# A change to a kernel

A Trainium2 kernel in raw Bass. Each change is traced through the code before it is run; then its result is given, and at the end why.

## The inputs

From the reference program:

~~~python
kernel_name = 'mk_gnn_resnorm_d2_gnn_r32_1b0e1d'
~~~

The reference program's inputs, by name, type and shape:

~~~text
x: float32 [3125, 128]
src: int32 [53125]
dst: int32 [53125]
edge_type_3: int32 [53125]
edge_weight: float32 [53125]
L0_gnn_W_self1: float32 [128, 150]
L0_gnn_W_neigh1: float32 [128, 150]
L0_gnn_b1: float32 [150]
L0_gnn_W_self2: float32 [150, 128]
L0_gnn_W_neigh2: float32 [150, 128]
L0_gnn_b2: float32 [128]
L1_gnn_W: float32 [3, 128, 128]
L1_gnn_gamma: float32 [128]
L1_gnn_beta: float32 [128]
L1_gnn_running_mean: float32 [128]
L1_gnn_running_var: float32 [128]
~~~

## The kernel

This version passes the check below. Parts that the changes do not touch are left out, as marked.

~~~python
from contextlib import ExitStack
import numpy as np
import concourse.bass as bass
from concourse import mybir
F32 = mybir.dt.float32
F16 = mybir.dt.float16
BF16 = mybir.dt.bfloat16
I32 = mybir.dt.int32
ALU = mybir.AluOpType
ACT = mybir.ActivationFunctionType
AX = mybir.AxisListType
P = 125
SLOTS = 5
BANK = 512
ROUND = 12582912.0
J = 19
JP = 20
WINDOW_SHARES = (9, 18)
DEPTH = 4
TYPE_STEP = 128
WEIGHT_SCALE = 64.0
BUILD_BANKS = 3
LAG = 2
RANKS = 128
X_LIMIT, WEIGHT_LIMIT, BIAS_LIMIT, EDGE_LIMIT = 32.0, 0.2, 16.0, 500.0
LOW = 2048.0
def gnn_block(nc, x, edges, ew, w_self1, w_neigh1, b1, w_self2, w_neigh2, b2,
              w_rel, gamma, beta, run_mean, run_var, out):
    E = edges.shape[1]
    src, dst, etype = (edges[k, 0:E] for k in range(3))
    N, F = x.shape
    H = w_self1.shape[1]
    R = w_rel.shape[0]
    LISTS = edges.shape[0]
    GATHERED, HIGH, LOWER, FULL, DENSE = (k * BANK for k in (3, 4, 5, 6, 7))
    TILES, CHUNKS = N // P, E // P
    H2 = H - F
    TRIPS = CHUNKS // SLOTS
    DTRIPS = TILES // SLOTS
    ACC = TILES * F
    BANKS = -(-ACC // BANK)
    WINDOW = P * J
    COLS = TILES * J
    KEYS = TILES + 1
    BUCKETS = KEYS * TILES
    HALF = BUCKETS // 2
    RING = KEYS // 2
    PAIRS = TILES // 2
    XW = 2 * F + 2
    FIELDS = 4
    SLOT_WORDS = (P * KEYS + TILES * FIELDS * KEYS) // 2
    SPLIT = (14, KEYS - 14)
    GROUPS = -(-TILES // 4)
# ... lines 54 to 56 left out
    with ExitStack() as ctx:
        def sb(name, shape, dt=F32):
            return ctx.enter_context(nc.sbuf_tensor(name, shape, dt))
        def sem(name):
            return ctx.enter_context(nc.semaphore(name))
        def sems(name, n=SLOTS):
            return [sem(f"{name}{k}") for k in range(n)]
# ... lines 64 to 68 left out
                def cut(shape, dt=F32):
                    n = 1
                    for d in shape[1:]:
                        n *= d
                    words = -(-n * mybir.dt.size(dt) // 4)
                    assert at[0] + words <= size // 4, (name, shape)
                    ap = whole[0:shape[0], at[0]:at[0] + words]
                    at[0] += words
                    if dt != F32:
                        ap = ap.bitcast(dt)
                    ap = ap[:, 0:n]
                    if len(shape) == 3:
                        ap = ap.rearrange("p (a b) -> p a b", b=shape[2])
                    if len(shape) == 4:
                        ap = ap.rearrange("p (a b c) -> p a b c", b=shape[2], c=shape[3])
                    return ap
                return cut
            return cutter
        g_table = nc.dram_tensor("g_table", (N, F), F32).ap()
        y_table = nc.dram_tensor("y_table", (R * N, F), F32).ap()
        rows_dram = nc.dram_tensor("rows_dram", (P, COLS), I32).ap()
        slots_dram = nc.dram_tensor("slots_dram", (RANKS, SLOT_WORDS), F32).ap()
        scales_dram = nc.dram_tensor("scales_dram", (P, 2 * COLS), F32).ap()
        ps = ctx.enter_context(nc.psum_tensor("ps", [128, 8 * BANK], F32))
        acc = ps
        DEG = BANKS * BANK
        x_sb = sb("x_sb", [P, TILES, F])
        w1s = sb("w1s", [F, H])
        w1n = sb("w1n", [F, H])
        w2 = sb("w2", [F, 2 * F])
        w2t = sb("w2t", [H2, 2 * F])
        b1a = sb("b1a", [F, 1])
        b1b = sb("b1b", [H2, 1])
        b2r = sb("b2r", [P, F])
        ident = sb("ident", [128, 128])
        eps = sb("eps", [128, 1])
# ... lines 105 to 111 left out
        mv = sb("mv", [P, SLOTS, 2])
        rstd = sb("rstd", [P, SLOTS])
        big = region("big", TILES * N * 2)
# ... lines 115 to 120 left out
        cut = big()
# ... lines 122 to 125 left out
        win_w = cut([P, TILES, J])
        bucket = cut([P, KEYS, COLS], F16)
        before = cut([P, KEYS, COLS], F16)
        rank_iota = cut([P, RANKS, JP], F16)
        rank_hot = cut([P, SLOTS, RANKS * JP], F16)
        rank = cut([P, TILES, JP], F16)
        values = cut([P, FIELDS, COLS], F16)
# ... lines 133 to 137 left out
        outside_h = cut([128, 16], F16)
        ones_all = cut([128, 1], F16)
        flag_row = cut([1, 2, HALF])
        outside = cut([128, 16])
        src_n, dst_n, src_hi, src_lo, dst_hi, dst_lo, tile_of, is_in, is_self, typ_n, is_r1 = (
            cut([P, COLS]) for _ in range(11))
        rel_row = cut([P, COLS], I32)
        cut = pairs()
        src_hot = [cut([RANKS, P * w], BF16) for w in SPLIT]
        dst_hot = [cut([RANKS, P * w], BF16) for w in SPLIT]
        cut = slots()
# ... lines 149 to 154 left out
        cut = slots()
# ... lines 156 to 160 left out
        cut = features()
# ... lines 162 to 164 left out
        cut = big()
        x1hl = cut([P, TILES, 2 * F], F16)
        rows_in = cut([P, COLS], I32)
# ... lines 168 to 170 left out
        FREED = -(-(TILES * F + 3 * COLS + SLOT_WORDS + 4 * F) * 4 // (N * 2))
# ... lines 172 to 174 left out
        idx_t = cut([P, 2, J], I32)
# ... lines 176 to 178 left out
        z_t = cut([P, 2, F])
        result = cut([P, TILES, F])
# ... lines 181 to 185 left out
        x1_self = cut([P, 2, F])
# ... lines 187 to 190 left out
        cut = big()
# ... lines 192 to 200 left out
        cut = slots()
# ... lines 202 to 204 left out
        cut = features()
        g_g_sb = cut([P, TILES, F])
        cut = pairs()
# ... lines 208 to 216 left out
        cut = big(2 * TILES * F + 12 * CHUNKS + N + P + SLOTS * (1 + F))
# ... lines 218 to 221 left out
        DST_IN, X_IN, W_IN, WINW_IN = (sem(n) for n in ("DST_IN", "X_IN", "W_IN", "WINW_IN"))
        WIN_IN = sems("WIN_IN", 3)
# ... lines 224 to 227 left out
        limits_checked, limits_summed = sem("limits_checked"), sem("limits_summed")
# ... lines 229 to 275 left out
        idx_ready = sem("idx_ready")
# ... lines 277 to 279 left out
        tile_done = sem("tile_done")
# ... lines 281 to 290 left out
        acc_read = sem("acc_read")
# ... lines 292 to 295 left out
        root3_ready = sem("root3_ready")
        out_ready = sem("out_ready")
# ... lines 298 to 300 left out
        root_inv3 = sem("root_inv3")
# ... lines 302 to 339 left out
        def bank(k, a=0, b=BANK):
            return ps[:, k * BANK + a:k * BANK + b]
        def nth(trip, k):
            return trip * SLOTS + (k + 1 - SLOTS)
        def one(t):
            return bass.ds(t, 1)
        def conv_bank(k, a=0, b=BANK):
            return bank(k + 1, a, b)
        def pipeline(eng, step):
            def trip(i, first=False, last=False):
                for k in range(SLOTS + (DEPTH if last else 0)):
                    back = lambda d, k=k: (i * SLOTS + (k - d), (k - d) % SLOTS, i + (k - d) // SLOTS)
                    has = lambda d, k=k: (not first or k - d >= 0) and (not last or k - d < SLOTS)
                    step(back, has)
            trip(0, first=True)
            with eng.Fori(1, DTRIPS - 1) as i:
                trip(i)
            trip(DTRIPS - 1, last=True)
        def previous_use(b, ring):
            return b - ring + 1 if b >= ring else max(c for c in range(KEYS) if c % ring == b) - KEYS + 1
        def window_loads(eng, queue, first, end):
            eng.wait_ge(starts_ready, 1)
            with eng.Fori(first, end) as t:
                start = eng.value_load(start_i[0:1, one(t)], min_val=0, max_val=E - WINDOW)
                eng.dma_start(win[:, :, bass.ds(t * J, J)],
                              edges[:, bass.ds(start, WINDOW)].rearrange("a (p j) -> p a j", j=J)).then_inc(WIN_IN[queue], 16)
        @block.sync
        def _(sp):
            sp.dma_start(dst_all, dst.rearrange("(p c) -> p c", p=P)).then_inc(DST_IN, 16)
            sp.dma_start(x_sb[:], x.rearrange("(t p) f -> p t f", p=P)).then_inc(X_IN, 16)
            window_loads(sp, 0, 0, WINDOW_SHARES[0])
            sp.dma_start(w1s[:], w_self1).then_inc(W_IN, 16)
            sp.dma_start(w1n[:], w_neigh1).then_inc(W_IN, 16)
            sp.dma_start(w2[:, 0:F], w_neigh2[0:F, :]).then_inc(W_IN, 16)
            sp.dma_start(w2[:, F:2 * F], w_self2[0:F, :]).then_inc(W_IN, 16)
            sp.dma_start(w2t[:, 0:F], w_neigh2[F:H, :]).then_inc(W_IN, 16)
            sp.dma_start(w2t[:, F:2 * F], w_self2[F:H, :]).then_inc(W_IN, 16)
            sp.dma_start(b1a[:], b1[0:F].rearrange("(p a) -> p a", a=1)).then_inc(W_IN, 16)
            sp.dma_start(b1b[:], b1[F:H].rearrange("(p a) -> p a", a=1)).then_inc(W_IN, 16)
            sp.dma_start(b2r[:], b2.rearrange("(a f) -> a f", a=1).partition_broadcast(P)).then_inc(W_IN, 16)
            sp.wait_ge(flag_ready, 1)
            fits = sp.value_load(flag_i[0:1, 0:1], min_val=0, max_val=1)
            with sp.If(fits):
                sp.wait_ge(numbers_ready, 1)
                sp.dma_start(rows_dram, rel_row).then_inc(rows_saved, 16)
                sp.dma_start(scales_dram[:, 0:COLS], dst_lo).then_inc(rows_saved, 16)
                sp.dma_start(scales_dram[:, COLS:2 * COLS], src_n).then_inc(rows_saved, 16)
                sp.wait_ge(sorted_kept, nth(DTRIPS + 1, SLOTS - 1))
                sp.wait_ge(ident_made, 4)
# ... lines 389 to 392 left out
                def store_rows(i):
                    for k in range(SLOTS):
                        sp.wait_ge(y_kept, nth(i + 2, k))
                        sp.dma_start(
                            y_table.rearrange("(r n) f -> n r f", r=R)[bass.ds((i * SLOTS + k) * P, P), :, :],
                            y_slot[:, k, :].rearrange("p (r f) -> p r f", r=R)).then_inc(y_stored[k], 16)
# ... lines 399 to 439 left out
        def _(pool):
            def iota(out_ap, pattern, base=0):
                return nc.gpsimd.iota(out_ap, pattern=pattern, base=base, channel_multiplier=0,
                                      allow_small_or_imprecise_dtypes=True)
# ... lines 444 to 470 left out
            with pool.If(fits):
# ... lines 472 to 474 left out
                for k in range(SLOTS):
                    pool.wait_ge(y_stored[k], 16 * DTRIPS)
                def gather(q, u, fresh):
                    pool.wait_ge(idx_ready, q + 1)
                    if not fresh:
                        pool.wait_ge(tile_done, q - 1)
                    pool.sem_inc(issued, 1)
                    for j in range(J):
                        pool.indirect_dma_start(
                            out=feat_t[:, u, j * F:(j + 1) * F], out_offset=None, in_=y_table,
                            in_offset=bass.IndirectOffsetOnAxis(ap=idx_t[:, u, j:j + 1], axis=0)).then_inc(landed[u], 16)
                for q in range(2):
                    gather(q, q, True)
                with pool.Fori(1, PAIRS // 2) as i:
                    for u in range(2):
                        gather(i * 2 + u, u, False)
            with pool.Else():
                nc.gpsimd.iota(g_node_iota[:], pattern=[[1, N]], base=0, channel_multiplier=0,
                               allow_small_or_imprecise_dtypes=True).then_inc(any_const_made, 1)
                nc.gpsimd.memset(g_zeros[:], 0.0).then_inc(any_const_made, 1)
                for layer, table in enumerate((x, g_table, y_table)):
# ... lines 496 to 501 left out
                    with pool.Fori(layer * TRIPS, (layer + 1) * TRIPS) as i:
                        for k in range(SLOTS):
# ... lines 504 to 506 left out
                            pool.indirect_dma_start(
                                out=g_feat[:, k, :], out_offset=None, in_=table,
                                in_offset=bass.IndirectOffsetOnAxis(ap=g_idx[:, k:k + 1], axis=0)).then_inc(any_landed[k], 16)
        @block.scalar
        def _(act):
            act.wait_ge(X_IN, 16)
            act.wait_ge(consts, 1)
            nc.scalar.activation(xhl[:, :, 0:F], x_sb[:], ACT.Copy).then_inc(high_ready, 1)
            window_loads(act, 1, WINDOW_SHARES[0], WINDOW_SHARES[1])
            act.wait_ge(flag_ready, 1)
            fits = act.value_load(flag_i[0:1, 0:1], min_val=0, max_val=1)
            with act.If(fits):
# ... lines 519 to 562 left out
                act.wait_ge(wr_turned, R)
                copy(wrT, ps[:, 7 * BANK:7 * BANK + R * F]).then_inc(wr_kept, 1)
                def second_conv(back, has):
                    if has(0):
                        t, k, _ = back(0)
                        act.wait_ge(var2_ready, t + 1)
                        nc.scalar.activation(rstd[:, k:k + 1], mv[:, k, 1:2], ACT.Sqrt, bias=eps[0:P, :]).then_inc(root2_ready, 1)
                    if has(2):
                        t, k, _ = back(2)
                        act.wait_ge(x1_ready, t + 1)
                        copy(x_sb[:, one(t), :].rearrange("p a f -> p (a f)"), row_x[0:P, k, :])
                        copy(x1hl[:, one(t), 0:F].rearrange("p a f -> p (a f)"), row_x[0:P, k, :]).then_inc(x1_kept, 1)
                        act.wait_ge(turned2, t + 1)
                        copy(cols[:, k, 0:P], conv_bank(k, 384, 384 + P)).then_inc(cols2_ready, 1)
                    if has(3):
                        t, k, i = back(3)
                        act.wait_ge(y_ready, t + (SLOTS + 1))
                        if not isinstance(i, int) or i > 0:
                            act.wait_ge(y_stored[k], 16 * i)
                        copy(y_slot[:, k, :], conv_bank(k, 0, R * F)[0:P, :]).then_inc(y_kept, 1)
                pipeline(act, second_conv)
                act.wait_ge(L1_IN, 16 * 3)
                def feed(q, u, fresh):
                    if not fresh:
                        act.wait_ge(tile_done, q - 1)
                    copy(idx_t[:, u, :], rows_in[:, bass.ds((q * 2 + 1) * J, J)]).then_inc(idx_ready, 1)
                for q in range(2):
                    feed(q, q, True)
                act.wait_ge(BN_IN, 16 * 4)
                nc.scalar.activation(bn_s, bn[:, 3, :], ACT.Sqrt, bias=eps[0:P, :]).then_inc(bn_root, 1)
                def copy_sums(q, fresh):
                    act.wait_ge(block_used, q * KEYS + KEYS)
                    if not fresh:
                        act.wait_ge(dense_done, q)
                    copy(sum_high, ps[:, HIGH:HIGH + 2 * P])
                    nc.scalar.activation(dense_sums[:, 2, :], ps[:, FULL:FULL + P], ACT.Copy, scale=1.0 / WEIGHT_SCALE).then_inc(sums_copied, 1)
                def roots(q):
                    act.wait_ge(var3_ready, q * 2 + 2)
                    nc.scalar.activation(rstd[:, 0:2], mv[:, 0:2, 1], ACT.Sqrt, bias=eps[0:P, :]).then_inc(root3_ready, 1)
                def keep_blocks(q, u, first=False, last=False):
                    if not first:
                        copy_sums(q - 1, first or isinstance(q, int) and q == 1)
                        if not last:
                            feed_next(q, u)
                    copy(x1_self[:, u, :], x_sb[:, one(q * 2), :].rearrange("p a f -> p (a f)")).then_inc(self_copied, 1)
                    for b in range(KEYS):
                        act.wait_ge(block_built, q * KEYS + b + 1)
                        if not (first and b < RING):
                            act.wait_ge(block_used, q * KEYS + previous_use(b, RING))
                        at = b % RING
                        o = b % BUILD_BANKS * BANK
                        copy(a02[:, at, :], ps[0:P, o:o + 2 * P])
                        copy(a1[:, at, :], ps[0:P, o + 2 * P:o + 3 * P]).then_inc(block_kept, 1)
                        if b == 17 and not first:
                            roots(q - 1)
                def feed_next(q, u):
                    if not isinstance(q, int) or 1 <= q < PAIRS - 1:
                        feed(q + 1, 1 - u, False)
                keep_blocks(0, 0, first=True)
                with act.Fori(1, PAIRS // 2) as i:
                    for u in (1, 0):
                        keep_blocks(i * 2 - u, u)
                keep_blocks(PAIRS - 1, 1)
                keep_blocks(PAIRS, 0, last=True)
                copy_sums(PAIRS, False)
                act.wait_ge(var3_ready, TILES)
                nc.scalar.activation(rstd[:, 0:1], mv[:, 0, 1:2], ACT.Sqrt, bias=eps[0:P, :]).then_inc(root3_ready, 1)
            with act.Else():
                def feed(layer, rows):
                    with act.Fori(0, TRIPS) as i:
                        for k in range(SLOTS):
                            act.wait_ge(any_chunk_done, nth(i + 1 + TRIPS * layer, k))
                            nc.scalar.copy(g_idx[:, k:k + 1], rows[:, bass.ds(i * SLOTS + k, 1)]).then_inc(any_idx_ready, 1)
                for k in range(SLOTS):
                    act.sem_inc(any_y_kept, 1)
                act.wait_ge(EDGES_IN, 32)
                feed(0, g_src_i)
                act.wait_ge(any_wr_turned, R)
                nc.scalar.copy(g_wrT[:].rearrange("p r f -> p (r f)"), acc[:, DEG:DEG + R * F]).then_inc(any_wr_kept, 1)
                act.wait_ge(X_IN, 16)
                act.wait_ge(W_IN, 16 * 9)
                act.wait_ge(any_mean_ready, 1)
                with act.Fori(0, DTRIPS) as i:
                    for k in range(SLOTS):
                        act.wait_ge(any_turned, nth(i + 1, k))
                        nc.scalar.copy(g_row_x[:, k, :], x_sb[:, bass.ds(i * SLOTS + k, 1), :])
                        nc.scalar.copy(g_row_m[:, k, :], g_mean_sb[:, bass.ds(i * SLOTS + k, 1), :]).then_inc(any_rows_ready, 1)
                    for k in range(SLOTS):
                        act.wait_ge(any_turned, nth(i + 2, k))
# ... lines 652 to 678 left out
        def _(dve):
            V = nc.vector
            steps = [0]
            def step(instruction):
                steps[0] += 1
                instruction.then_inc(dve_step, 1)
                dve.wait_ge(dve_step, steps[0])
# ... lines 686 to 698 left out
            def count_outside(c, checks, limit):
                n, width = checks.shape
                step(V.tensor_scalar(is_out[0:n, 0:width], checks, limit, None, ALU.is_gt, ALU.add,
                                     accum_out=outside[0:n, 2 * c:2 * c + 1]))
                step(V.tensor_scalar(is_out[0:n, 0:width], checks, -limit, None, ALU.is_lt, ALU.add,
                                     accum_out=outside[0:n, 2 * c + 1:2 * c + 2]))
# ... lines 705 to 724 left out
            step(V.tensor_scalar(dst_n, src_hi, -1.0, float(TILES), ALU.mult, ALU.add))
            step(V.tensor_tensor(dst_n, dst_n, is_self, ALU.mult))
            step(V.tensor_tensor(dst_n, dst_n, src_hi, ALU.add))
            step(V.scalar_tensor_tensor(out=dst_n, in0=dst_n, scalar=1.0, in1=is_in, op0=ALU.add, op1=ALU.mult))
            for b in range(KEYS):
                mark = V.tensor_scalar(bucket[:, b, :], dst_n, float(b + 1), None, ALU.is_equal)
            mark.then_inc(buckets_marked, 1)
            dve.wait_ge(W_IN, 16 * 9)
            dve.wait_ge(WINW_IN, 16 * TILES)
            checked = ((w1s[:], WEIGHT_LIMIT), (w1n[:], WEIGHT_LIMIT),
                       (w2[:], WEIGHT_LIMIT), (w2t[:], WEIGHT_LIMIT), (b1a[:], BIAS_LIMIT), (b1b[:], BIAS_LIMIT),
                       (win_w.rearrange("p t j -> p (t j)"), EDGE_LIMIT))
            for c, (checks, limit) in enumerate(checked):
                count_outside(c + 1, checks, limit)
            V.tensor_copy(outside_h, outside).then_inc(limits_checked, 1)
            marks = bucket.rearrange("p b (t j) -> p (b t) j", j=J)
            ahead = before.rearrange("p b (t j) -> p (b t) j", j=J)
            dve.wait_ge(prefixes_counted, 1)
# ... lines 743 to 745 left out
            for j in range(1, J):
                step(V.tensor_tensor(ahead[:, :, j], ahead[:, :, j - 1], marks[:, :, j - 1], ALU.add))
            V.tensor_tensor(before, before, bucket, ALU.mult).then_inc(ranks_parts, 1)
            dve.wait_ge(WINW_IN, 16 * TILES)
            V.scalar_tensor_tensor(out=rel_row, in0=typ_n, scalar=float(N), in1=src_n, op0=ALU.mult, op1=ALU.add)
            V.tensor_scalar(is_r1, typ_n, 1.0, None, ALU.is_equal)
            step(V.scalar_tensor_tensor(out=dst_lo, in0=dst_lo, scalar=1.0, in1=is_in, op0=ALU.add, op1=ALU.mult))
# ... lines 753 to 765 left out
            step(V.tensor_copy(flag_row, ps[0:1, 0:2 * BANK].rearrange("p (b c) -> p b c", b=2)[:, :, 0:HALF]))
            dve.wait_ge(limits_summed, 1)
            step(V.tensor_reduce(flag_f[0:1, 4:5], ps[0:1, 4 * BANK:4 * BANK + 16], AX.X, ALU.add))
            V.tensor_scalar(flag_f[0:1, 4:5], flag_f[0:1, 4:5], 0.5, None, ALU.is_lt)
# ... lines 770 to 777 left out
            with dve.If(fits):
# ... lines 779 to 849 left out
                def first_conv(back, has):
                    if has(1):
                        mean(*back(1)[0:2])
                    if has(4):
                        self_part(*back(4)[0:2])
# ... lines 855 to 857 left out
                def second_conv(back, has):
# ... lines 859 to 878 left out
                    if has(1):
                        t, k, _ = back(1)
                        dve.wait_ge(root2_ready, t + 1)
                        V.reciprocal(rstd[:, k:k + 1], rstd[:, k:k + 1]).then_inc(root_inv, 1)
                        dve.wait_ge(root_inv, t + 1)
                        dve.wait_ge(y_ready, t + 1)
# ... lines 885 to 899 left out
                def one_hots(q, h, fresh=False):
                    w, at = SPLIT[h], h * SPLIT[0]
                    if not fresh:
                        dve.wait_ge(block_built, q * KEYS + (at + w - KEYS))
                    t = one(q * 2)
                    hot = lambda v: hots[h][:, v, :].rearrange("p (n b) -> p n b", b=w)
                    col = lambda f: records[:, t, f * KEYS + at:f * KEYS + at + w].broadcast_to([RANKS, P, w])
                    typ = lambda r: place_typ[r][:, t, at:at + w].broadcast_to([RANKS, P, w])
                    V.tensor_tensor(hot(4), places[h], typ(1), ALU.is_equal).then_inc(hot1_step, 1)
                    V.tensor_tensor(hot(0), places[h], col(0), ALU.is_equal)
                    V.tensor_tensor(hot(1), places[h], col(1), ALU.is_equal)
                    V.tensor_tensor(hot(2), places[h], typ(2), ALU.is_equal)
                    dve.wait_ge(hot1_step, q * 4 + (2 * h + 1))
                    V.tensor_tensor(hot(3), hot(4), col(2), ALU.mult).then_inc(hot1_step, 1)
                    dve.wait_ge(hot1_step, q * 4 + (2 * h + 2))
                    V.tensor_tensor(hot(4), hot(4), col(3), ALU.mult).then_inc(hots_made[h], 1)
                def destinations(q, u, fresh=False):
                    if not fresh:
                        dve.wait_ge(tile_done, q - 1)
                    for j in range(J):
                        c = (q * 2 + 1) * J + j
                        made = V.tensor_scalar(dst_t[:, u, j * P:(j + 1) * P], place_f, scales_in[:, one(c)],
                                               scales_in[:, one(c + COLS)], ALU.is_equal, ALU.mult)
                    made.then_inc(dst_ready, 1)
# ... lines 924 to 931 left out
                step(V.tensor_tensor(bn_b, bn[:, 1, :], bn_b, ALU.subtract))
                def join_sums(q):
                    dve.wait_ge(sums_copied, q + 1)
                    V.scalar_tensor_tensor(out=dense_sums[:, 0:2, :].rearrange("p a n -> p (a n)"), in0=ps[:, LOWER:LOWER + 2 * P],
                                           scalar=1.0 / LOW, in1=sum_high, op0=ALU.mult, op1=ALU.add).then_inc(sums_joined, 1)
                def norm_in(q, kind, alone=False):
                    s = q * 8 + (0 if kind or alone else 4)
                    t = q * 2 + kind
                    xt = x_sb[:, one(t), :].rearrange("p a f -> p (a f)")
                    z = z_t[:, kind, :]
                    dve.wait_ge((dense_done, tile_done)[kind], q + 1)
                    read = (dense_read, acc_read)[kind]
                    o = (DENSE, GATHERED)[kind]
                    V.tensor_tensor(z, ps[0:P, o:o + F], xt, ALU.add).then_inc(read, 1)
                    dve.wait_ge(read, q + 1)
                    V.tensor_tensor(z, z, bn_a, ALU.mult).then_inc(norm_step, 1)
                    dve.wait_ge(norm_step, s + 1)
                    V.tensor_tensor(z, z, bn_b, ALU.add).then_inc(norm_step, 1)
                    dve.wait_ge(norm_step, s + 2)
                    V.scalar_tensor_tensor(out=z, in0=z, scalar=0.0, in1=xt, op0=ALU.max, op1=ALU.add).then_inc(norm_step, 1)
                    dve.wait_ge(norm_step, s + 3)
                    V.bn_stats(stats[:, kind, :], z).then_inc(norm_step, 1)
                    dve.wait_ge(norm_step, s + 4)
                    dve.sem_inc(wait_taken, 1)
                    V.bn_aggr(mv[:, kind, :], stats[:, kind, :]).then_inc(var3_ready, 1)
                def norm_out(q, kinds=2):
                    dve.wait_ge(root3_ready, q + 1)
                    V.reciprocal(rstd[:, 0:kinds], rstd[:, 0:kinds]).then_inc(root_inv3, 1)
                    dve.wait_ge(root_inv3, q + 1)
                    for kind in range(kinds):
                        V.tensor_scalar(result[:, one(q * 2 + kind), :].rearrange("p a f -> p (a f)"), z_t[:, kind, :],
                                        mv[:, kind, 0:1], rstd[:, kind:kind + 1],
                                        ALU.subtract, ALU.mult).then_inc(out_ready, 1)
                def pair(q, u, last=False):
                    join_sums(q - 1)
                    norm_in(q - 1, 1)
                    one_hots(q, 1)
                    norm_in(q - 1, 0)
                    if not last:
                        destinations(q, u, isinstance(q, int) and q < 2)
                    norm_out(q - 1)
                    if not last:
                        one_hots(q + 1, 0)
                one_hots(1, 0)
                with dve.Fori(1, PAIRS // 2) as i:
                    for u in (1, 0):
                        pair(i * 2 - u, u)
                pair(PAIRS - 1, 1)
                pair(PAIRS, 0, last=True)
                join_sums(PAIRS)
                norm_in(PAIRS, 0, alone=True)
                norm_out(PAIRS, 1)
            with dve.Else():
                dve.wait_ge(WINW_IN, 16 * TILES)
                steps = [0]
                def step(instruction):
                    steps[0] += 1
                    instruction.then_inc(any_dve_step, 1)
                    dve.wait_ge(any_dve_step, steps[0])
# ... lines 991 to 1001 left out
                with dve.Fori(0, TRIPS) as i:
                    for k in range(SLOTS):
# ... lines 1004 to 1006 left out
                        V.tensor_scalar(g_hi_hot[:, k, :], g_node_iota[:, 0:TILES], g_dst_hi[:, c], None,
                                        ALU.is_equal).then_inc(any_deg_hot, 1)
                dve.wait_ge(TYPES_IN, 32)
                V.tensor_copy(g_src_f[:], g_src_i[:])
# ... lines 1011 to 1025 left out
                def onehots(layer):
                    with dve.Fori(0, TRIPS) as i:
                        for k in range(SLOTS):
                            c = bass.ds(i * SLOTS + k, 1)
                            dve.wait_ge(any_chunk_done, nth(i + 1 + TRIPS * layer, k))
                            if layer == 2:
                                V.tensor_scalar(g_onehot[:, k, :], g_node_iota[:], g_dst_f[:, c], g_scale[:, c], ALU.is_equal,
                                                ALU.mult).then_inc(any_onehot_ready, 1)
                            else:
                                V.tensor_scalar(g_onehot[:, k, :], g_node_iota[:], g_dst_f[:, c], None,
                                                ALU.is_equal).then_inc(any_onehot_ready, 1)
                def summed(layer):
                    for k in range(SLOTS):
                        dve.wait_ge(any_chunk_done, nth(TRIPS * (layer + 1) + 1, k))
# ... lines 1040 to 1091 left out
        def _(pe):
# ... lines 1093 to 1106 left out
                    last = mm(ps[0:1, h * BANK:h * BANK + HALF], ones_h[:, 0:1], marks[:, h * HALF:(h + 1) * HALF, j],
                              start=(j == 0), stop=(j == J - 1))
            last.then_inc(buckets_counted, 1)
            pe.wait_ge(limits_checked, 1)
            mm(ps[0:1, 4 * BANK:4 * BANK + 16], ones_all, outside_h, start=True, stop=True).then_inc(limits_summed, 1)
            pe.wait_ge(ranks_parts, 1)
            for b in range(KEYS):
                last = mm(ps[0:P, 7 * BANK:7 * BANK + COLS], ident_h, before[:, b, :], start=(b == 0), stop=(b == KEYS - 1))
            last.then_inc(ranks_summed, 1)
            pe.wait_ge(flag_ready, 1)
            fits = pe.value_load(flag_i[0:1, 0:1], min_val=0, max_val=1)
            with pe.If(fits):
                for k in range(SLOTS):
# ... lines 1120 to 1218 left out
                def dense_out(q):
                    pe.wait_ge(sums_joined, q + 1)
                    pe.wait_ge(sums_copied, q + 1)
                    if not isinstance(q, int) or q > 0:
                        pe.wait_ge(dense_read, q)
                    for n, r in enumerate((0, 2, 1)):
                        last = mm(ps[0:P, DENSE:DENSE + F], dense_sums[:, n, :], wrT[:, r * F:(r + 1) * F],
                                  start=(n == 0), stop=(n == 2))
                    last.then_inc(dense_done, 1)
                def build(q, b, first):
                    h = int(b >= SPLIT[0])
                    hot = hots[h].rearrange("p v (n b) -> p (v n) b", b=SPLIT[h])[:, :, b - h * SPLIT[0]]
                    if b in (0, SPLIT[0]):
                        pe.wait_ge(hots_made[h], q + 1)
                    if not (first and b < BUILD_BANKS):
                        pe.wait_ge(block_kept, q * KEYS + previous_use(b, BUILD_BANKS))
                    o = b % BUILD_BANKS * BANK
                    source = hot[:, 0:P]
                    mm(ps[0:P, o:o + 2 * P], source, hot[:, P:3 * P], start=True, stop=True)
                    mm(ps[0:P, o + 2 * P:o + 3 * P], source, hot[:, 3 * P:4 * P], start=True, stop=False)
                    mm(ps[0:P, o + 2 * P:o + 3 * P], source, hot[:, 4 * P:5 * P], start=False, stop=True).then_inc(block_built, 1)
                def use(q, b, u):
                    pe.wait_ge(block_kept, q * KEYS + b + 1)
                    at = b % RING
                    first, last = b == 0, b == KEYS - 1
                    if last:
                        high, low_ = (x1hl[:, one(q * 2), c:c + F].rearrange("p a f -> p (a f)") for c in (0, F))
                        pe.wait_ge(self_copied, q + 1)
                    else:
                        high, low_ = (x1hl[:, b, c:c + F] for c in (0, F))
                    mm(ps[:, HIGH:HIGH + 2 * P], high, a02[:, at, :], start=first, stop=last)
                    mm(ps[:, LOWER:LOWER + 2 * P], low_, a02[:, at, :], start=first, stop=last)
                    mm(ps[:, FULL:FULL + P], x1_self[:, u, :] if last else x_sb[:, b, :], a1[:, at, :],
                       start=first, stop=last).then_inc(block_used, 1)
                def dense(q, u, first=False):
                    for b in range(KEYS + LAG):
                        if b < KEYS:
                            build(q, b, first)
                        if b == LAG and not first:
                            pe.wait_ge(sums_joined, q)
                            pe.wait_ge(sums_copied, q)
                        if b >= LAG:
                            use(q, b - LAG, u)
                        if b == 8 and not first:
                            dense_out(q - 1)
                def gathered(q, u, i, first=False):
                    pe.wait_ge(dst_ready, q + 1)
                    if not first:
                        pe.wait_ge(acc_read, q)
                    pe.wait_ge(landed[u], (i + 1) * (16 * J))
                    for j in range(J):
                        last = mm(ps[0:P, GATHERED:GATHERED + F], dst_t[:, u, j * P:(j + 1) * P],
                                  feat_t[:, u, j * F:(j + 1) * F], start=(j == 0), stop=(j == J - 1))
                    last.then_inc(tile_done, 1)
# ... lines 1273 to 1278 left out
                        gathered(i * 2 - u, u, i - u)
                dense(PAIRS - 1, 1)
                gathered(PAIRS - 1, 1, PAIRS // 2 - 1)
                dense(PAIRS, 0)
                dense_out(PAIRS)
            with pe.Else():
                mm = nc.tensor.matmul
                def clear(b, width=BANK):
                    mm(acc[0:P, b * BANK:b * BANK + width], g_zeros[:], g_node_iota[:, 0:width], start=True, stop=False,
                       skip_group_check=True)
# ... lines 1289 to 1301 left out
                def aggregate(layer):
                    for b in range(BANKS):
                        clear(b)
                    with pe.Fori(layer * TRIPS, (layer + 1) * TRIPS) as i:
                        for k in range(SLOTS):
                            pe.wait_ge(any_landed[k], 16 * i + 16)
                            pe.wait_ge(any_onehot_ready, nth(i + 1, k))
                            for t in range(TILES):
                                last = mm(acc[0:P, t * F:(t + 1) * F], g_onehot[:, k, t * P:(t + 1) * P], g_feat[:, k, :],
                                          start=False, stop=False, skip_group_check=True)
                            last.then_inc(any_chunk_done, 1)
# ... lines 1313 to 1356 left out
_INS = ["x", "edges", "edge_weight", "L0_gnn_W_self1", "L0_gnn_W_neigh1", "L0_gnn_b1",
        "L0_gnn_W_self2", "L0_gnn_W_neigh2", "L0_gnn_b2", "L1_gnn_W", "L1_gnn_gamma", "L1_gnn_beta",
        "L1_gnn_running_mean", "L1_gnn_running_var"]
def kernel(**inputs):
# ... lines 1361 to 1367 left out
    for name in _INS:
        a = np.ascontiguousarray(inputs[name])
        arrays[f"in_{name}"] = a
        args.append(nc.dram_tensor(f"in_{name}", a.shape, mybir.dt.from_np(a.dtype), kind="ExternalInput").ap())
    out = nc.dram_tensor("out", arrays["in_x"].shape, F32, kind="ExternalOutput").ap()
# ... lines 1373 to 1376 left out
~~~

## The check

Each version is built for the chip and then run in the instruction-level simulator with its race detector on. The run must end, and the outputs must be finite and agree with the reference within bounds. A version can fail by a data race, a semaphore race, a deadlock, NaN or inf, wrong values, a read of memory that it has not written, or a refusal by the build. The simulator fills memory that was never written with NaN and refuses most reads of bytes that still belong to an earlier tile.

## Change 1, to the kernel above

~~~diff
--- before.py
+++ after.py
@@ -488,6 +488,7 @@
                 with pool.Fori(1, PAIRS // 2) as i:
                     for u in range(2):
                         gather(i * 2 + u, u, False)
+                gather(PAIRS, 0, False)
             with pool.Else():
                 nc.gpsimd.iota(g_node_iota[:], pattern=[[1, N]], base=0, channel_multiplier=0,
                                allow_small_or_imprecise_dtypes=True).then_inc(any_const_made, 1)
@@ -585,7 +586,7 @@
                 def feed(q, u, fresh):
                     if not fresh:
                         act.wait_ge(tile_done, q - 1)
-                    copy(idx_t[:, u, :], rows_in[:, bass.ds((q * 2 + 1) * J, J)]).then_inc(idx_ready, 1)
+                    copy(idx_t[:, u, :], rows_in[:, bass.ds(q * (2 * J), J)]).then_inc(idx_ready, 1)
                 for q in range(2):
                     feed(q, q, True)
                 act.wait_ge(BN_IN, 16 * 4)
@@ -599,12 +600,11 @@
                 def roots(q):
                     act.wait_ge(var3_ready, q * 2 + 2)
                     nc.scalar.activation(rstd[:, 0:2], mv[:, 0:2, 1], ACT.Sqrt, bias=eps[0:P, :]).then_inc(root3_ready, 1)
-                def keep_blocks(q, u, first=False, last=False):
+                def keep_blocks(q, u, first=False):
                     if not first:
                         copy_sums(q - 1, first or isinstance(q, int) and q == 1)
-                        if not last:
-                            feed_next(q, u)
-                    copy(x1_self[:, u, :], x_sb[:, one(q * 2), :].rearrange("p a f -> p (a f)")).then_inc(self_copied, 1)
+                        feed(q + 1, 1 - u, False)
+                    copy(x1_self[:, u, :], x_sb[:, one(q * 2 + 1), :].rearrange("p a f -> p (a f)")).then_inc(self_copied, 1)
                     for b in range(KEYS):
                         act.wait_ge(block_built, q * KEYS + b + 1)
                         if not (first and b < RING):
@@ -615,18 +615,15 @@
                         copy(a1[:, at, :], ps[0:P, o + 2 * P:o + 3 * P]).then_inc(block_kept, 1)
                         if b == 17 and not first:
                             roots(q - 1)
-                def feed_next(q, u):
-                    if not isinstance(q, int) or 1 <= q < PAIRS - 1:
-                        feed(q + 1, 1 - u, False)
                 keep_blocks(0, 0, first=True)
                 with act.Fori(1, PAIRS // 2) as i:
                     for u in (1, 0):
                         keep_blocks(i * 2 - u, u)
                 keep_blocks(PAIRS - 1, 1)
-                keep_blocks(PAIRS, 0, last=True)
-                copy_sums(PAIRS, False)
+                copy_sums(PAIRS - 1, False)
+                roots(PAIRS - 1)
                 act.wait_ge(var3_ready, TILES)
-                nc.scalar.activation(rstd[:, 0:1], mv[:, 0, 1:2], ACT.Sqrt, bias=eps[0:P, :]).then_inc(root3_ready, 1)
+                nc.scalar.activation(rstd[:, 1:2], mv[:, 1, 1:2], ACT.Sqrt, bias=eps[0:P, :]).then_inc(root3_ready, 1)
             with act.Else():
                 def feed(layer, rows):
                     with act.Fori(0, TRIPS) as i:
@@ -901,7 +898,7 @@
                     w, at = SPLIT[h], h * SPLIT[0]
                     if not fresh:
                         dve.wait_ge(block_built, q * KEYS + (at + w - KEYS))
-                    t = one(q * 2)
+                    t = one(q * 2 + 1)
                     hot = lambda v: hots[h][:, v, :].rearrange("p (n b) -> p n b", b=w)
                     col = lambda f: records[:, t, f * KEYS + at:f * KEYS + at + w].broadcast_to([RANKS, P, w])
                     typ = lambda r: place_typ[r][:, t, at:at + w].broadcast_to([RANKS, P, w])
@@ -917,7 +914,7 @@
                     if not fresh:
                         dve.wait_ge(tile_done, q - 1)
                     for j in range(J):
-                        c = (q * 2 + 1) * J + j
+                        c = q * (2 * J) + j
                         made = V.tensor_scalar(dst_t[:, u, j * P:(j + 1) * P], place_f, scales_in[:, one(c)],
                                                scales_in[:, one(c + COLS)], ALU.is_equal, ALU.mult)
                     made.then_inc(dst_ready, 1)
@@ -934,9 +931,9 @@
                     dve.wait_ge(sums_copied, q + 1)
                     V.scalar_tensor_tensor(out=dense_sums[:, 0:2, :].rearrange("p a n -> p (a n)"), in0=ps[:, LOWER:LOWER + 2 * P],
                                            scalar=1.0 / LOW, in1=sum_high, op0=ALU.mult, op1=ALU.add).then_inc(sums_joined, 1)
-                def norm_in(q, kind, alone=False):
-                    s = q * 8 + (0 if kind or alone else 4)
-                    t = q * 2 + kind
+                def norm_in(q, kind):
+                    s = q * 8 + 4 * (1 - kind)
+                    t = q * 2 + (1 - kind)
                     xt = x_sb[:, one(t), :].rearrange("p a f -> p (a f)")
                     z = z_t[:, kind, :]
                     dve.wait_ge((dense_done, tile_done)[kind], q + 1)
@@ -954,12 +951,12 @@
                     dve.wait_ge(norm_step, s + 4)
                     dve.sem_inc(wait_taken, 1)
                     V.bn_aggr(mv[:, kind, :], stats[:, kind, :]).then_inc(var3_ready, 1)
-                def norm_out(q, kinds=2):
+                def norm_out(q, kinds=(0, 1)):
                     dve.wait_ge(root3_ready, q + 1)
-                    V.reciprocal(rstd[:, 0:kinds], rstd[:, 0:kinds]).then_inc(root_inv3, 1)
+                    V.reciprocal(rstd[:, kinds[0]:2], rstd[:, kinds[0]:2]).then_inc(root_inv3, 1)
                     dve.wait_ge(root_inv3, q + 1)
-                    for kind in range(kinds):
-                        V.tensor_scalar(result[:, one(q * 2 + kind), :].rearrange("p a f -> p (a f)"), z_t[:, kind, :],
+                    for kind in kinds:
+                        V.tensor_scalar(result[:, one(q * 2 + (1 - kind)), :].rearrange("p a f -> p (a f)"), z_t[:, kind, :],
                                         mv[:, kind, 0:1], rstd[:, kind:kind + 1],
                                         ALU.subtract, ALU.mult).then_inc(out_ready, 1)
                 def pair(q, u, last=False):
@@ -967,8 +964,7 @@
                     norm_in(q - 1, 1)
                     one_hots(q, 1)
                     norm_in(q - 1, 0)
-                    if not last:
-                        destinations(q, u, isinstance(q, int) and q < 2)
+                    destinations(q, u, isinstance(q, int) and q < 2)
                     norm_out(q - 1)
                     if not last:
                         one_hots(q + 1, 0)
@@ -976,11 +972,14 @@
                 with dve.Fori(1, PAIRS // 2) as i:
                     for u in (1, 0):
                         pair(i * 2 - u, u)
-                pair(PAIRS - 1, 1)
-                pair(PAIRS, 0, last=True)
-                join_sums(PAIRS)
-                norm_in(PAIRS, 0, alone=True)
-                norm_out(PAIRS, 1)
+                pair(PAIRS - 1, 1, last=True)
+                destinations(PAIRS, 0)
+                join_sums(PAIRS - 1)
+                norm_in(PAIRS - 1, 1)
+                norm_in(PAIRS - 1, 0)
+                norm_out(PAIRS - 1)
+                norm_in(PAIRS, 1)
+                norm_out(PAIRS, (1,))
             with dve.Else():
                 dve.wait_ge(WINW_IN, 16 * TILES)
                 steps = [0]
@@ -1242,7 +1241,7 @@
                     at = b % RING
                     first, last = b == 0, b == KEYS - 1
                     if last:
-                        high, low_ = (x1hl[:, one(q * 2), c:c + F].rearrange("p a f -> p (a f)") for c in (0, F))
+                        high, low_ = (x1hl[:, one(q * 2 + 1), c:c + F].rearrange("p a f -> p (a f)") for c in (0, F))
                         pe.wait_ge(self_copied, q + 1)
                     else:
                         high, low_ = (x1hl[:, b, c:c + F] for c in (0, F))
@@ -1279,8 +1278,8 @@
                         gathered(i * 2 - u, u, i - u)
                 dense(PAIRS - 1, 1)
                 gathered(PAIRS - 1, 1, PAIRS // 2 - 1)
-                dense(PAIRS, 0)
-                dense_out(PAIRS)
+                dense_out(PAIRS - 1)
+                gathered(PAIRS, 0, PAIRS // 2)
             with pe.Else():
                 mm = nc.tensor.matmul
                 def clear(b, width=BANK):
~~~

### Trace

1. Hunks in order.
- Pool: adds `gather(PAIRS, 0, False)` (`idx_t`, `feat_t` slot 0, `landed[0]`, `issued`).
- Scalar `feed`: columns of `rows_in` move from tile 2q+1 to 2q.
- Scalar `keep_blocks`: always feeds q+1 after the first; `x1_self` takes tile 2q+1. `feed_next` goes.
- Scalar tail: `keep_blocks(PAIRS)` goes; `copy_sums(PAIRS - 1)`, `roots(PAIRS - 1)` and a root of `rstd[:, 1:2]` follow.
- Vector: `one_hots` reads tile 2q+1, `destinations` tile 2q.
- Vector: `norm_in` and `norm_out` swap tiles.
- Vector: `pair` always calls `destinations`; the tail is rewritten.
- Tensor: `use` reads `x1hl` at 2q+1; the tail becomes `dense_out(PAIRS - 1)`, `gathered(PAIRS, 0, PAIRS // 2)`.

2. Sizes. The printed names fit TILES = 25: a multiple of 5, odd because the old tail handled one lone tile, above 18 from the window shares, and KEYS*TILES/2 at most one bank. Then KEYS = 26, RING = 13, PAIRS = 12, COLS = 475, `SPLIT` = (14, 12). Dense tiles become 1, 3, ..., 23 (q = 0..11), gathered tiles 0, 2, ..., 24 (q = 0..12). All 25 are covered once.

3. Do indices stay inside? `rows_in` at q = 12 is columns 456..474, ending at 475. `scales_in` reaches c = 474 and c + COLS = 949, inside 950. Dense reads reach tile 23. `result` at q = 12, kind 1 is tile 24. `rel_row`, `dst_lo` and `src_n` are saved over all COLS, and `SLOT_WORDS` counts all TILES. The lines building `place_typ` and `records` are left out, but their indexing takes any tile. The ranges close.

4. Do gather, feed and destinations count to 13? `feed` runs for 0 and 1, then `keep_blocks(q)` for q = 1..11 feeds 2..12, so `idx_ready` reaches 13. At q = 11, u = 1 the target is slot 0, matching `gather(12, 0)`. `act.wait_ge(tile_done, q - 1)` is 11, so `gathered(10)`, last consumer of slot 0, is complete, and its landed rows imply that the index was read. Pool gathers 0, 1, 2..11, 12. `landed[0]` receives q = 0, 2, ..., 12, seven times 16*19 = 304, total 2128; `gathered(12, 0, 6)` waits for 7*304 = 2128, the full count. The Trainium skill's DMA page warns that two DMAs sharing a semaphore make intermediate counts ambiguous; here the next gather on a slot waits for `tile_done`, so every threshold is the full total issued so far. `dst_ready`: the q = 0 call is among lines left out, then 1..11 from `pair` and 12 from the tail make 13.

5. Can `feed(12)` inside `keep_blocks(11)` deadlock? It needs `gathered(10)`, which Tensor issues before `dense(11)`. That needs `dst_ready` 11 from `pair(10)` and `acc_read` 10 from `norm_in(9, 1)`, also in `pair(10)`. `pair(10)` needs `roots(9)`, issued by Scalar in `keep_blocks(10)` at b = 17, which comes earlier. No cycle.

6. `pair(11, 1, last=True)`: `join_sums(10)`, `norm_in(10, 1)`, `one_hots(11, 1)` waiting for `block_built` 286 (all of dense 10), `norm_in(10, 0)` waiting for `dense_done` 11, which `dense(11)` produces at b = 8. Build 14 needs `hots_made[1]` 12, already issued before that wait. `destinations(11, 1)` and `norm_out(10)` follow; the latter needs `roots(10)` at b = 17. `one_hots(11, 0)` came from `pair(10)`. Nothing asks for one-hots of 12.

7. The tail, by hand. Tensor ends `dense(11)` with `block_used` 312, then runs `gathered(11)` with `acc_read` 11 and `landed[1]` 6*304. Scalar `copy_sums(11)` waits for 312 and `dense_done` 11, making `sums_copied` 12. Vector `destinations(12, 0)` needs `tile_done` 11; `join_sums(11)` then makes `sums_joined` 12. `norm_in(11, 1)` needs `tile_done` 12. Tensor `dense_out(11)` needs both sums at 12 and `dense_read` 11, making `dense_done` 12 for `norm_in(11, 0)`. `gathered(12)` needs `acc_read` 12, given by `norm_in(11, 1)`. Every wait has a producer earlier in the order.

8. `norm_step` thresholds: s is 8q for kind 1 and 8q+4 for kind 0, with kind 1 issued first. At q = 11 they are 88 and 92; at q = 12 kind 1 starts at 96, after 24 calls of four. `var3_ready` reaches 24 for `roots(11)` and 25 for the last root. `root3_ready` goes 12, 13, and `norm_out(12, (1,))` waits for 13 and touches only `rstd[:, 1:2]`. All agree.

9. Does `rstd` or `mv` race? `roots(11)` overwrites `rstd` once both aggregates of q = 11 finish, after `norm_out(10)` on the FIFO Vector engine. The last root comes after `norm_in(12, 1)`, itself behind `norm_out(11)`. The new `bn_aggr` into `mv[:, 1, :]` is behind Vector's wait for `root3_ready` 12, so Scalar has already read it.

10. Does `norm_in(12, 1)` overwrite `z_t[:, 1, :]` under `norm_out(11)`? The kind-1 `tensor_scalar` is the instruction just in front, and `tile_done` 13 does not cover it. This is write after read on one engine. The Trainium skill gives Vector a strict FIFO and says the next op does not start until the pipe empties; its stale-read warning concerns a read after a write. The reader has consumed its input by then, so the write stays behind it. The reads of that call's first add are `ps` bank 3, waited for, and `x_sb`.

11. PSUM banks. `gathered(12)` writes bank 3 after `acc_read` 12. `dense_out(11)` writes bank 7 after `dense_read` 11, while its inputs are fenced by both sums. Vector reads of banks 3 and 7 wait for `tile_done` and `dense_done`. No two engines share a bank unordered.

12. Is the self block consistent? `one_hots`, `x1_self` and both `x1hl` slices all moved to 2q+1, and `norm_in(q, 0)` adds `x_sb` of 2q+1. `idx_t`, `dst_t` and `norm_in(q, 1)` all use 2q. `x1_self` slot u is rewritten only after `copy_sums(q - 1)` has waited for every earlier use.

13. Order of results: `out_ready` now rises for tile 2q+1 before 2q, formerly the reverse. A store after an even count or the total is unaffected; one that waits for an odd count would read a tile too early. The store lines are left out, so this stays open and is not counted as a fault.

14. Forecast: the role swap is complete in every printed place and all counts close at 12 dense and 13 gathered tiles. The riskiest new access is the last gather into slot 0, closed by `pe.wait_ge(landed[u], (i + 1) * (16 * J))` at 2128 and by the `tile_done` waits. A pass is expected; the residual risk is a data race at the unseen output stores.

Verdict before the run: it passes the check (chance of passing: 77 in 100).

### Result

The version failed with a data race.

~~~text
RaceCondition: Single-core race (core 0)
WRITE(big) without proper synchronization with prior op READ(big) which is DVE instruction #1368, but this WRITE is only synchronized with DVE instructions through #1366.
Prior Instruction I-5466 : DVE TensorScalarPtr out=[dt.float32@big_set+21039:[[39063, 125], [1, 128]]] in=[dt.float32@big_set+18351:[[39063, 125], [1, 128]], dt.float32@mv_set+2:[[10, 125], [1, 1]], dt.float32@rstd_set+1:[[5, 125], [1, 1]]] op0=AluOpType.subtract reverse0=False op1=AluOpType.mult reverse1=False apply_transpose=False is_tensor_scalar_addr=False is_scalar_tensor_tensor=False is_tensor_tensor_scan=False negate_second_output=False  update:S[out_ready]++1
Current Instruction I-5490 : DVE TensorTensor wait:S[tile_done]>=12 out=[dt.float32@big_set+18351:[[39063, 125], [1, 128]]] in=[dt.float32@ps_set+1536:[[4096, 125], [1, 128]], dt.float32@x_sb_set+2816:[[3200, 125], [1, 128]]] op=AluOpType.add  update:S[acc_read]++1
~~~

## Trying a fix

The current instruction waits for `tile_done` 12 and reads PSUM word 1536 (bank 3) and `x_sb` tile 2816/128 = 22, so it is the first add of `norm_in(11, 1)`. It writes `z_t[:, 1, :]`, which DVE #1368, the kind 1 `tensor_scalar` of `norm_out(10)`, reads. The `root_inv3` wait covers only the reciprocal, #1366. In the loop, the `hot1_step` waits of `one_hots(q + 1, 0)` cover the reads. `pair(PAIRS - 1, 1, last=True)` drops that call, and `tile_done` 12 depends on nothing that Vector does after the read. Step 10 excuses the twin, `norm_in(PAIRS, 1)` behind `norm_out(PAIRS - 1)`, by queue order. Each write needs a wait for the read's completion. `out_ready`, raised by the readers themselves, gives 2*11 = 22 and 2*12 = 24. `norm_in(11, 0)` is covered through `dense_done` 12 and `sums_joined` 12.

~~~diff
--- before.py
+++ after.py
@@ -976,7 +976,9 @@
                 destinations(PAIRS, 0)
                 join_sums(PAIRS - 1)
+                dve.wait_ge(out_ready, 2 * PAIRS - 2)
                 norm_in(PAIRS - 1, 1)
                 norm_in(PAIRS - 1, 0)
                 norm_out(PAIRS - 1)
+                dve.wait_ge(out_ready, 2 * PAIRS)
                 norm_in(PAIRS, 1)
                 norm_out(PAIRS, (1,))
~~~

Both waits name counts that earlier Vector instructions supply, so they cannot deadlock, and the next increment of `out_ready` is issued after each wait. They also order the later writes of `mv` and, through `var3_ready`, Scalar's writes of `rstd`. The totals stay as the change left them. The remaining risk is in the left-out output stores, whose counts may assume the former tile order near the end; earlier stores have likely already run without a message. Chance of passing: 85 in 100.

The patched version passed the check.

The run bears out both waits together; no run tried either alone, and the patched version was not run on a chip. The patch cures the fault: each wait is a real completion count. It gives up at most the overlap of Vector's first add with the two preceding normalisations, at two places in the tail, and no part of the change. The forecast's remark on output stores is a guess at left-out lines, and the pass shows no fault there.

## Why change 1 failed

The rule that decides the case comes from the message: before a Vector instruction overwrites bytes that it does not itself read, an earlier read of them by a Vector compute instruction must be covered by a wait or an explicit drain, and issue order does not count. Before the change every `norm_out` with a later `norm_in` on the same `z_t` rows had such a wait between them, either through `hot1_step` or, in the old tail, through `dense_done`.

For the reported pair likely only the checker objects: 19 `destinations` operations and one `join_sums` lie between, and the Trainium skill gives Vector a strict FIFO queue (PSUM page) and a drain after each operation (Vector page). No chip run shows it.

The trace in hindsight. Step 10 asked the right question, but at the later of two places: `norm_in(12, 1)` against `norm_out(11)`. It noted that `tile_done` 13 does not cover the reader, then closed on FIFO order and the drain, assuming that the check accepts engine order as synchronisation. It also overstated the drain: the page it rests on adds that a next operation that is not held starts earlier, so the drain does not settle two adjacent operations. The patched version adds a wait there too.

The pair met first, `norm_in(PAIRS - 1, 1)` after `norm_out(10)`, was walked in step 7 for deadlock only. Step 6 said "Nothing asks for one-hots of 12" without listing the `hot1_step` waits that left with that call. The code's own `dve.wait_ge(root_inv3, q + 1)` and `dve.wait_ge(norm_step, s + 1)` after Vector's own instructions showed that same-engine order is written out here.

The old tail, whose `norm_in(PAIRS, 0, alone=True)` also followed `norm_out` with no one-hots between, was covered: `dense_done` 13 needs `sums_joined` 13, from the later `join_sums(PAIRS)`. Step 13's open doubt about stores did not cause this failure.

To carry over. When a peeled last trip drops a call between a read and the next write of a reused buffer on one engine, list the self-waits in that call and check that another wait covers the last reader. A wait on a different engine helps only if its chain starts at that reader or at a later instruction of the reader's engine.
